# A change to a kernel

A Trainium2 kernel in raw Bass. Each change is traced through the code before it is run; then its result is given, and at the end why.

## The inputs

From the reference program:

~~~python
kernel_name = 'mk_lm_tower_d1_tok_ids512_r4_9d927a'
~~~

The reference program's inputs, by name, type and shape:

~~~text
x: int32 [2, 2048]
L0_tok_weight: float32 [64, 128]
L0_tok_end_ids: int32 [2]
L0_attn_Wq: float32 [8, 16]
L0_attn_Wk: float32 [8, 16]
L0_attn_Wv: float32 [8, 16, 16]
L0_attn_Wm: float32 [128, 128]
L0_ffn_ln_g: float32 [128]
L0_ffn_ln_b: float32 [128]
L0_ffn_w_r: float32 [8, 128]
L0_ffn_b_r: float32 [8]
L0_ffn_W1: float32 [8, 128, 512]
L0_ffn_b1: float32 [8, 512]
L0_ffn_W2: float32 [8, 512, 128]
L0_ffn_b2: float32 [8, 128]
~~~

## The kernel

This version passes the check below. Parts that the changes do not touch are left out, as marked.

~~~python
from contextlib import ExitStack
import numpy as np
import concourse.bass as bass
from concourse import mybir
F32 = mybir.dt.float32
F32R = mybir.dt.float32r
BF16 = mybir.dt.bfloat16
I32 = mybir.dt.int32
ALU = mybir.AluOpType
ACT = mybir.ActivationFunctionType
AX = mybir.AxisListType
P = 128
B, T, D = 2, 2048, 128
SYM = 64
STATES = 3
CLS = STATES * SYM
ROWS = B * CLS
NT = ROWS // P
H, HD = 8, 16
PAIRS = H // 2
E, DH = 8, 512
FT = DH // P
J = T // P
EPS = 1e-5
HALF = 64
GRP = 32
BIG = 1e18
BANK = 512
HT = 2 * B
R_HEAD, R_LOW, R_SQ, R_MAX, R_PEN = 8, 2, 3, 5, 16
def build(nc, x, weight, end_ids, columns, wv, wm, b_r, w1, ffn_columns, b2, w2, out):
    ctx = ExitStack()
    with ctx:
        def sb(name, shape, dt=F32):
            return ctx.enter_context(nc.sbuf_tensor(name, shape, dt))
        def sem(name):
            return ctx.enter_context(nc.semaphore(name))
        ps = ctx.enter_context(nc.psum_tensor("ps", [P, 8, BANK], F32))
# ... lines 39 to 54 left out
        ident = sb("ident", [P, P])
        ident_r = sb("ident_r", [P, P], F32R)
        iota_part = sb("iota_part", [P, 1])
# ... lines 58 to 61 left out
        hot_id = sb("hot_id", [P, HT])
        before = sb("before", [P, E, E])
        neg_half = sb("neg_half", [P, NT])
        one_col = sb("one_col", [P, 1])
        sels = sb("sels", [P, 4, P], BF16)
        sel_k, sel_q, sel_n, sel_kind = (sels[:, a] for a in range(4))
        bases = sb("bases", [P, CLS + P + 4], BF16)
        base_k, base_n, pick = bases[:, 0:CLS], bases[:, CLS:CLS + P], bases[:, CLS + P:]
# ... lines 70 to 73 left out
        warm = sb("warm", [P, 1])
# ... lines 75 to 83 left out
        cls = sb("cls", [P, B, J])
        total_row = sb("total_row", [B, P])
        total_none = sb("total_none", [B, P])
        carry_row = sb("carry_row", [B, P + 1])
# ... lines 88 to 90 left out
        cls_row = sb("cls_row", [B * J, P], BF16)
# ... lines 92 to 94 left out
        end_hot = sb("end_hot", [SYM, 4])
# ... lines 96 to 101 left out
        xn_t = sb("xn_t", [P, 2 * P])
# ... lines 103 to 106 left out
        wk_rows = sb("wk_rows", [P, PAIRS, GRP])
        wq_rows = sb("wq_rows", [P, PAIRS, GRP])
        wv_diag = sb("wv_diag", [P, 2, H, HD])
        k_sq = sb("k_sq", [P, CLS])
        k_val = sb("k_val", [P, CLS])
        k_part = sb("k_part", [P, CLS])
        keys = sb("keys", [P, STATES, 2, SYM], F32R)
        tab = sb("tab", [P, NT, 2, D], F32R)
        k_high, q_high = (tab[:].rearrange("p t k d -> p (t k d)")[:, a:a + CLS] for a in (0, CLS))
# ... lines 116 to 118 left out
        max_pad = sb("max_pad", [P, NT, PAIRS, GRP], F32R)
        prob = sb("prob", [P, NT, PAIRS, STATES, P])
        early = prob[:].rearrange("p t g s q -> p (t g s q)").bitcast(BF16)
        hot_code = early[:, 0:B * J * GRP].rearrange("p (k r) -> p k r", k=B * J)
# ... lines 123 to 138 left out
        base = sb("base", [P, NT, D])
# ... lines 140 to 150 left out
        gate_t = sb("gate_t", [E, ROWS])
        hid = sb("hid", [P, 2, FT, ROWS])
        acc = sb("acc", [P, NT, D])
# ... lines 154 to 162 left out
        clsdram_out = sem("clsdram_out")
        clsall_in = sem("clsall_in")
        y_out = sem("y_out")
# ... lines 166 to 171 stand in the diff
        identr_ready = sem("identr_ready")
        iota_ready = sem("iota_ready")
        iotasym_ready = sem("iotasym_ready")
# ... lines 175 to 177 left out
        before_ready = sem("before_ready")
# ... lines 179 to 188 left out
        carrycol_ready = sem("carrycol_ready")
# ... lines 190 to 194 left out
        cls_ready = sem("cls_ready")
        hot_ready = sem("hot_ready")
        krow_done = sem("krow_done")
        qrow_done = sem("qrow_done")
        v_done = sem("v_done")
        ksq_ready = sem("ksq_ready")
        kval_ready = sem("kval_ready")
        khigh_ready = sem("khigh_ready")
# ... lines 203 to 211 left out
        vnum_ready = sem("vnum_ready")
        vden_ready = sem("vden_ready")
        clsrow_done = sem("clsrow_done")
        clsrow_ready = sem("clsrow_ready")
        coef_ready = sem("coef_ready")
        u_ready = sem("u_ready")
        hotid_ready = sem("hotid_ready")
        score_done = sem("score_done")
        negmax_ready = sem("negmax_ready")
# ... lines 221 to 224 left out
        prob_ready = sem("prob_ready")
        den_done = sem("den_done")
        num_done = sem("num_done")
        rden_ready = sem("rden_ready")
        headst_ready = sem("headst_ready")
# ... lines 230 to 240 left out
        base_ready = sem("base_ready")
# ... lines 242 to 247 left out
        lead_ready = sem("lead_ready")
        tanh_ready = sem("tanh_ready")
        gate_ready = sem("gate_ready")
# ... lines 251 to 257 stand in the diff
        hot_out = sem("hot_out")
        y_done = sem("y_done")
# ... lines 260 to 279 stand in the diff
            sp.dma_start(x_i[:], x.rearrange("b (p j) -> p b j", p=P)).then_inc(x_in, 16)
            sp.dma_start(emb[:], weight).then_inc(emb_in, 16)
            def load_w1(e):
# ... lines 283 to 286 left out
            for dst, src in ((wm_sb[:], wm), (br_row[:], b_r.to_broadcast([P, E])), (ffn_cols[:], ffn_columns),
                             (b2_rows[:], b2)):
                sp.dma_start(dst, src).then_inc(small_in, 16)
# ... lines 290 to 312 left out
        def _(pool):
# ... lines 314 to 320 left out
            G = nc.gpsimd
# ... lines 322 to 328 left out
            G.affine_select(out=ident[:], in_=ident[:], compare_op=ALU.not_equal, fill=1.0,
                            base=0, pattern=[[-1, P]], channel_multiplier=1).then_inc(ident_ready, 1)
            G.iota(iota_part[:], pattern=[[0, 1]], base=0, channel_multiplier=1, **loose).then_inc(ident_ready, 1)
            G.iota(iota_row[:], pattern=[[1, SYM]], base=0, channel_multiplier=0, **loose).then_inc(iota_ready, 1)
            G.iota(iota_state[:], pattern=[[1, STATES]], base=0, channel_multiplier=0, **loose).then_inc(iota_ready, 1)
            step(G.affine_select(out=head_mask[:], in_=head_mask[:], compare_op=ALU.is_ge, fill=0.0,
                                 base=0, pattern=[[-HD, H]], channel_multiplier=1))
            G.affine_select(out=half_mask[:, 0:1], in_=half_mask[:, 0:1], compare_op=ALU.is_ge, fill=0.0,
                            base=HALF - 1, pattern=[[0, 1]], channel_multiplier=-1).then_inc(mask_ready, 1)
            G.affine_select(out=half_mask[:, 1:2], in_=half_mask[:, 1:2], compare_op=ALU.is_ge, fill=0.0,
                            base=-HALF, pattern=[[0, 1]], channel_multiplier=1).then_inc(mask_ready, 1)
            settle()
            G.affine_select(out=head_mask[:], in_=head_mask[:], compare_op=ALU.is_ge, fill=0.0,
# ... lines 342 to 349 stand in the diff
                dst = rows[:].rearrange("p g (m r) -> p g m r", r=R_HEAD)[:, :, 0:2, 0:parts]
                G.tensor_scalar(dst, pairs.unsqueeze(3).to_broadcast([P, PAIRS, 2, parts]), column, factor, ALU.mult,
                                ALU.mult).then_inc(wrows_ready, 1)
            def root(k, i):
                pool.wait_ge(var_ready, i)
                G.tensor_tensor(rstd[:, k, 0:2] if k else rstd[:, 0], var[:, k, 0:2] if k else var[:, 0],
                                neg_half[:, 0:2] if k else neg_half[:], ALU.pow).then_inc(rstd_ready, 1)
            def low_w1(e):
                pool.wait_ge(w1hi_ready, e)
                G.tensor_tensor(w1_lo[:, e], w1_f[:, e], w1_hi[:, e].bitcast(F32), ALU.subtract).then_inc(w1lo_ready, 1)
            head_rows(wk_rows, wk_col, 5, 0.5)
            head_rows(wq_rows, wq_col, 3, 1.0)
            root(1, 1)
            pool.wait_ge(wv_in, 16)
            for m in range(2):
                G.tensor_tensor(wv_diag[:, m, m::2], wv_rows[:].unsqueeze(1).to_broadcast([P, PAIRS, HD]),
                                head_mask[:, m::2].unsqueeze(2).to_broadcast([P, PAIRS, HD]), ALU.mult).then_inc(diag_ready, 1)
            root(0, 2)
            pool.wait_ge(rstd_ready, 2)
            G.tensor_scalar(base_scale[:], rstd[:, 0], 1.0, None, ALU.add).then_inc(coef_ready, 1)
            step(G.tensor_tensor(base_prod[:], mv[:, :, 0], rstd[:, 0], ALU.mult))
# ... lines 371 to 382 stand in the diff
                    G.tensor_tensor(rstd3[:, i, k:k + 1], var3[:, i, k:k + 1], neg_half[:, 0:1],
                                    ALU.pow).then_inc(rstd3_ready, 1)
                pool.wait_ge(rstd3_ready, 2 * i + 2)
                G.tensor_scalar(scale3[:, i:i + 1], rstd3[:, i, 0:1], 1.0, None, ALU.add).then_inc(coef3_ready, 1)
                G.tensor_scalar(shift3[:, i:i + 1], mv3[:, i, 0:1], rstd3[:, i, 0:1], -1.0, ALU.mult,
                                ALU.mult).then_inc(coef3_ready, 1)
            for i in range(NT):
                rows_scale(i)
            for e in range(3, E):
                low_w1(e)
        @block.scalar
        def _(act):
            A = nc.scalar.activation
# ... lines 396 to 433 stand in the diff
            A(count[:], ps[:, BK_CNT, SYM:SYM + B * STATES], ACT.Copy).then_inc(count_ready, 1)
            def residual_base(i):
                src = ps[:, BK_REST, 0:D] if i == 2 else ps[:, BK_H0, i * D:(i + 1) * D]
                A(u_h0[:, i], src, ACT.Identity, scale=base_scale[:, i:i + 1],
                  bias=base_shift[:, i:i + 1]).then_inc(u_ready, 1)
            def weigh_values(b):
                for s in range(STATES):
                    c = b * STATES + s
                    A(v_num[:, b, s].rearrange("p g n -> p (g n)"), ps[:, BK_V, s * D:(s + 1) * D], ACT.Copy,
                      scale=count[:, c:c + 1]).then_inc(vnum_ready, 1)
# ... lines 444 to 454 stand in the diff
                A(hn_hi[:, tile_cols(i)], ps[:, BK_HNT, 0:P], ACT.Identity, scale=g_col, bias=b_col).then_inc(hnhi_ready, 1)
            def base_rows(i):
                act.wait_ge(coef3_ready, 2 * i + 2)
                act.wait_ge(hn_ready, i + 1)
                A(base[:, i], ps[:, BK_ATT[i], 0:P], ACT.Identity, scale=scale3[:, i:i + 1],
                  bias=shift3[:, i:i + 1]).then_inc(base_ready, 1)
            def first_gelu(i):
                act.wait_ge(first_done, i + 1)
                for f in range(FT):
                    A(hid[:, 0, f, tile_cols(i)], ps[:, BK_FIRST[i], f * P:(f + 1) * P], ACT.Gelu,
                      bias=b1_col[:, 0, f:f + 1]).then_inc(gelu_ready, 1)
            act.wait_ge(coef_ready, 2)
            for i in range(NT):
                residual_base(i)
            act.wait_ge(v_done, 1)
# ... lines 470 to 491 stand in the diff
            for e in range(1, E):
                if e == 2:
                    act.wait_ge(lead_ready, 1)
                    A(tanh[:], lead[:], ACT.Tanh).then_inc(tanh_ready, 1)
                for f in range(FT):
# ... lines 497 to 500 left out
                    A(hid[:, e % 2, f], ps[:, BK_UP[f], 0:ROWS], ACT.Gelu, bias=b1_col[:, e, f:f + 1]).then_inc(gelu_ready, 1)
# ... lines 502 to 506 left out
            for g in range(Y_GROUPS):
                act.wait_ge(y_done, g + 1)
                A(y[:, g * 2 // J, g * 2 % J:g * 2 % J + 2],
                  ps[:, BK_Y[g % 8], :].rearrange("p (j k d) -> p j k d", j=2, k=2)[:, :, 0], ACT.Copy).then_inc(y_hi, 1)
        @block.vector
        def _(dve):
# ... lines 513 to 515 left out
                n += 1
                ins.then_inc(dve_step, 1)
# ... lines 518 to 555 stand in the diff
            for s, k in ((1, 1), (2, 0)):
                step(V.tensor_scalar(end_hot[:, s:s + 1], iota_part[0:SYM], ends_f[0:SYM, k:k + 1], 1.5,
                                     ALU.is_equal, ALU.mult))
            settle()
            blocks = [SYM, 4, SYM]
            V.tensor_tensor(gather[:], ident[0:SYM, 0:SYM].unsqueeze(1).to_broadcast(blocks),
                            end_hot[:].unsqueeze(2).to_broadcast(blocks), ALU.add).then_inc(gather_ready, 1)
            dve.wait_ge(x_in, 16)
            step(V.tensor_scalar(code0[:], x_i[:], ends_f[:, 0:1], 2.0, ALU.is_equal, ALU.mult))
# ... lines 565 to 590 left out
            V.tensor_tensor_scan(carry_row[:, 0:P][:, ::-1], total_none[:, ::-1], total_row[:, ::-1], 0.0,
                                 ALU.mult, ALU.add).then_inc(carry_ready, 1)
            hot_symbols(J // 2, J)
            dve.wait_ge(rstd_ready, 1)
            for i in range(2):
                V.tensor_scalar(xn[:, i], ps[:, BK_H0, i * D:(i + 1) * D], mv[:, i, 0:1], rstd[:, 1, i:i + 1], ALU.subtract,
                                ALU.mult).then_inc(xn_ready, 1)
            dve.wait_ge(carrycol_ready, 1)
            for b in range(B):
                step(V.tensor_tensor_scan(final[:, b, ::-1], no_end[:, b, ::-1], code[:, b, ::-1],
                                          carry[:, b:b + 1], ALU.mult, ALU.add))
            settle()
# ... lines 603 to 608 stand in the diff
                                state[:, b].unsqueeze(2).to_broadcast(mine), iota_state[:].unsqueeze(1).to_broadcast(mine),
                                ALU.is_equal).then_inc(hot_ready, 1)
            hot_symbols(J, 2 * J)
            V.scalar_tensor_tensor(out=cls[:].rearrange("p b j -> p (b j)"), in0=state[:].rearrange("p b j -> p (b j)"),
                                   scalar=float(SYM), in1=x_b[:], op0=ALU.mult, op1=ALU.add).then_inc(cls_ready, 1)
# ... lines 614 to 618 left out
            V.tensor_scalar(var[:, 0], mv[:, :, 1], EPS, None, ALU.add).then_inc(var_ready, 1)
# ... lines 620 to 632 left out
            for m in range(2):
                V.scalar_tensor_tensor(out=keys[:, :, m], in0=ps[:, BK_ROW, m * SYM:(m + 1) * SYM].unsqueeze(1)
                                       .to_broadcast([P, STATES, SYM]), scalar=0.0,
                                       in1=k_part[:].rearrange("p (s c) -> p s c", s=STATES), op0=ALU.is_equal,
                                       op1=ALU.mult).then_inc(keys_ready, 1)
            def maxima(i):
                for k in (0, 1):
                    dve.wait_ge(score_done, 2 * i + k + 1)
                    V.tensor_reduce(neg_max[:, i, 2 * k:2 * k + 2],
                                    ps[:, BK_SCORE + 2 * k:BK_SCORE + 2 * k + 2, 0:ROWS].rearrange("p g (m n) -> p g m n", m=2),
                                    AX.X, ALU.max, negate=True).then_inc(negmax_ready, 1)
                dve.wait_ge(negmax_ready, 2 * i + 2)
                parts = max_pad[:, i, :, 0:2 * R_HEAD].rearrange("p g (m r) -> p g m r", r=R_HEAD)
                V.tensor_copy(parts[:, :, :, R_MAX], neg_max[:, i]).then_inc(pad_ready, 1)
# ... lines 647 to 655 stand in the diff
            def moments(i):
                dve.wait_ge(att_done, i + 1)
                step(V.bn_stats(stats3[:, i], ps[:, BK_ATT[i], 0:P]))
# ... lines 659 to 661 left out
                V.tensor_scalar(var3[:, i, 1:2], mv3[:, i, 1:2], 1.0 + EPS, EPS * EPS, ALU.mult, ALU.add).then_inc(var3_ready, 1)
                V.tensor_scalar(var3[:, i, 0:1], mv3[:, i, 1:2], EPS, None, ALU.add).then_inc(var3_ready, 1)
            def double_norm(i):
                dve.wait_ge(rstd3_ready, 2 * i + 1)
                V.tensor_scalar(hn[:, i], ps[:, BK_ATT[i], 0:P], mv3[:, i, 0:1], rstd3[:, i, 1:2], ALU.subtract,
                                ALU.mult).then_inc(hn_ready, 1)
            def low_rows(i):
                dve.wait_ge(hnt_ready, i + 1)
                dve.wait_ge(hnhi_ready, i + 1)
                V.tensor_tensor(hn_lo[:, tile_cols(i)], hn_t[:, tile_cols(i)], hn_hi[:, tile_cols(i)].bitcast(F32),
# ... lines 672 to 681 stand in the diff
            moments(2)
            low_rows(0)
            low_rows(1)
            double_norm(2)
# ... lines 686 to 688 left out
            V.tensor_tensor(logit[:], ps[:, BK_LOGIT, 0:NT * E].rearrange("p (t e) -> p t e", t=NT),
                            br_row[:].unsqueeze(1).to_broadcast([P, NT, E]), ALU.add).then_inc(logit_ready, 1)
            dve.wait_ge(logit_ready, 1)
            dve.wait_ge(before_ready, 1)
            pairs = [P, NT, E, E]
            other = logit[:].unsqueeze(2).to_broadcast(pairs)
            own = logit[:].unsqueeze(3).to_broadcast(pairs)
# ... lines 696 to 702 left out
            step(V.tensor_reduce(rank[:], above[:], AX.X, ALU.add))
# ... lines 704 to 706 left out
            step(V.tensor_tensor(picked[:], chosen[:], logit[:], ALU.mult))
            settle()
            step(V.tensor_reduce(pair_sum[:, :, 0], picked[:], AX.X, ALU.add))
            settle()
            V.scalar_tensor_tensor(out=lead[:], in0=pair_sum[:].to_broadcast([P, NT, E]), scalar=-0.5, in1=logit[:], op0=ALU.mult,
                                   op1=ALU.add).then_inc(lead_ready, 1)
            dve.wait_ge(tanh_ready, 1)
# ... lines 714 to 733 stand in the diff
                    dve.wait_ge(clsall_in, 16)
                    dve.wait_ge(hotid_ready, 6)
# ... lines 736 to 753 stand in the diff
                V.tensor_tensor(dst, ps[:, BK_Y[g % 8], :].rearrange("p (j k d) -> p j k d", j=2, k=2)[:, :, 1], dst,
                                ALU.add).then_inc(y_ready, 1)
        @block.tensor
        def _(pe):
            M = nc.tensor.matmul
            pe.wait_ge(fill_ready, FILLS)
            M(ps[:, BK_CNT, 0:4], sel_kind, pick, start=True, stop=True).then_inc(kind_done, 1)
            M(ps[:, BK_KEYS, 0:CLS], sel_k, base_k, start=True, stop=False)
            M(ps[:, BK_QUER, 0:CLS], sel_q[0:1], base_k[0:1], start=True, stop=False)
# ... lines 763 to 765 left out
            for i, c in ((0, slice(0, P)), (1, slice(P, 2 * P))):
                mm = M(ps[:, BK_H0, i * D:(i + 1) * D], gathered[:, c], emb[:], start=True, stop=True)
            mm.then_inc(h0_done, 1)
            pe.wait_ge(total_ready, B)
            nc.tensor.transpose(ps[0:B, BK_ROW, 0:P], local[:, :, 0], ident[:]).then_inc(total_done, 1)
            M(ps[:, BK_REST, 0:D], gathered[:, HALF:HALF + P], emb[:], start=True, stop=True).then_inc(h0_done, 1)
            pe.wait_ge(carry_ready, 1)
            nc.tensor.transpose(ps[:, BK_ROW, 0:B], carry_row[:, 1:P + 1], ident[0:B, 0:B]).then_inc(carry_done, 1)
            for i in range(2):
                pe.wait_ge(xn_ready, i + 1)
                xt = nc.tensor.transpose(ps[:, BK_XNT, i * P:(i + 1) * P], xn[:, i], ident[:])
            xt.then_inc(xnt_done, 1)
            pe.wait_ge(xnt_ready, 1)
# ... lines 779 to 789 stand in the diff
            pe.wait_ge(kind_ready, 2)
# ... lines 791 to 797 stand in the diff
            counted = cnt2[:].rearrange("k m c -> k (m c)")
# ... lines 799 to 804 stand in the diff
                    mm = M(ps[m * HALF:(m + 1) * HALF, BK_V, s * D:(s + 1) * D], xn_t[:, s * SYM:(s + 1) * SYM],
                           wv_diag[:, m].rearrange("p h e -> p (h e)"), start=True, stop=True)
            mm.then_inc(v_done, 1)
# ... lines 808 to 813 stand in the diff
                    pe.wait_ge(negmax_ready, 2 * i + k - 1)
                for g in (2 * k, 2 * k + 1):
                    mm = M(ps[:, BK_SCORE + g, 0:ROWS], quer[group(g), tile_cols(i)],
                           keys[group(g)].rearrange("p s m c -> p m s c"), start=True, stop=True)
                mm.then_inc(score_done, 1)
            def turn_rest(i):
# ... lines 820 to 824 left out
                M(ps[:, BK_MAXT, 0:P], ident_r[:], quer[:, tile_cols(i)], start=True, stop=False)
            def turn_maxima(i):
                pe.wait_ge(pad_ready, 2 * (i + 1))
                M(ps[:, BK_MAXT, 0:P], max_pad[:, i].rearrange("p g r -> p (g r)"), ident_r[:], start=False,
                  stop=True).then_inc(maxt_done, 1)
            def arguments(i, pairs):
                pe.wait_ge(querm_ready, i + 1)
                for g in pairs:
# ... lines 833 to 842 stand in the diff
                return ((0, 0, P),) if i == 0 else ((1, 0, P),) if i == 2 else ((0, 0, HALF), (1, HALF, P))
            def denominators(i):
# ... lines 845 to 853 stand in the diff
                        for g in range(PAIRS):
                            mm = M(ps[group(g), BK_DEN[i], a:z], shared, prob[:, i, g, s, a:z],
# ... lines 856 to 865 stand in the diff
                            mm = M(ps[group(g), BK_NUM[i], a:z], v_num[:, b, s, g], prob[:, i, g, s, a:z],
                                   start=(s == 0), stop=(s == STATES - 1))
                mm.then_inc(num_done, 1)
            def output(i):
# ... lines 870 to 878 stand in the diff
            def turn_rows(i):
                pe.wait_ge(hn_ready, i + 1)
                if i == 0:
                    pe.wait_ge(prob_ready, NT * PAIRS)
                else:
                    pe.wait_ge(hnhi_ready, i)
                nc.tensor.transpose(ps[:, BK_HNT, 0:P], hn[:, i], ident[:]).then_inc(hnt_done, 1)
            def route(i):
                pe.wait_ge(hnt_ready, i + 1)
                if i == 0:
                    pe.wait_ge(headst_ready, 2)
                M(ps[:, BK_LOGIT, i * E:(i + 1) * E], hn_t[:, tile_cols(i)], wr_t, start=True, stop=True).then_inc(logit_done, 1)
# ... lines 891 to 896 stand in the diff
                    mm = M(ps[:, BK_FIRST[i], f * P:(f + 1) * P], w1_f[:, 0, f * P:(f + 1) * P], hn_t[:, tile_cols(i)],
                           start=True, stop=True)
                mm.then_inc(first_done, 1)
            def gelus(e, f):
                return NT * FT + (e - 1) * FT + f + 1 if e else NT * FT
            def up(e):
                pe.wait_ge(w1lo_ready, e)
                if e == 1:
                    pe.wait_ge(hnhi_ready, NT)
                for f in range(FT):
                    c = slice(f * P, (f + 1) * P)
                    dst = ps[:, BK_UP[f], 0:ROWS]
                    if e == 1:
                        pe.wait_ge(gelu_ready, (2 * FT, 2 * FT, 2 * FT, 3 * FT)[f])
                        if f == 1:
                            pe.wait_ge(base_ready, 2)
                        if f == 2:
                            pe.wait_ge(logit_ready, 1)
                    else:
                        pe.wait_ge(gelu_ready, gelus(e - 1, f))
                    M(dst, w1_hi[:, e, c], hn_hi[:], start=True, stop=False)
                    M(dst, w1_lo[:, e, c], hn_hi[:], start=False, stop=False)
                    if e == 1 and f == 0:
                        pe.wait_ge(hnlo_ready, NT)
                    M(dst, w1_hi[:, e, c], hn_lo[:], start=False, stop=True).then_inc(up_done, 1)
            def down(e, tiles):
                pe.wait_ge(w2_in[e], 16)
                if e:
                    pe.wait_ge(gelu_ready, gelus(e, FT - 1))
                if e >= 2:
                    pe.wait_ge(acc_ready, NT * (e - 1))
                for i in tiles:
                    if e == 0:
                        pe.wait_ge(gelu_ready, FT * (i + 1))
                    for f in range(FT):
                        mm = M(ps[:, down_bank(e, i), tile_cols(i)], hid[:, e % 2, f, tile_cols(i)], w2_f[:, e, f],
                               start=(f == 0), stop=(f == FT - 1))
                    mm.then_inc(down_done, 1)
            every = range(NT)
            scores(0, 0)
            scores(0, 1)
            turn_rest(0)
# ... lines 939 to 969 stand in the diff
            turn_rows(2)
            route(2)
            first_up(2)
            down(0, (1,))
# ... lines 974 to 991 stand in the diff
            pe.wait_ge(hot_out, HOT_STEPS)
            for g in range(Y_GROUPS):
                b, j0 = g * 2 // J, g * 2 % J
                pe.wait_ge(tab_ready, 2 if g < Y_GROUPS // 2 else 3)
                if g == 7:
                    pe.wait_ge(acc_ready, NT * E)
# ... lines 998 to 1000 left out
                for k in range(2):
                    dst = ps[:, BK_Y[g % 8], k * 2 * D:(k + 1) * 2 * D]
                    for m, (t, i) in enumerate((whole, shared)):
                        mm = M(dst, hot[:, t, j0 + k], tab[:, i].rearrange("p k d -> p (k d)"), start=(m == 0), stop=(m == 1))
# ... lines 1005 to 1032 left out
~~~

## The check

Each version is built for the chip and then run in the instruction-level simulator with its race detector on. The run must end, and the outputs must be finite and agree with the reference within bounds. A version can fail by a data race, a semaphore race, a deadlock, NaN or inf, wrong values, a read of memory that it has not written, or a refusal by the build. The simulator fills memory that was never written with NaN and refuses most reads of bytes that still belong to an earlier tile. The race detector takes semaphore waits and drains, with what follows from them, as order. Queue order serves between TensorE's matmuls and transposes, except in the row-tile case below; on another engine it does not order a compute instruction's write after an earlier compute instruction's read, whatever the distance. It also counts as data races, when nothing orders them, two engines on one PSUM bank and 32-partition quadrant, reads included; two matmuls from different row tiles of one tiling mode into one bank and quadrant; and two Pool instructions in which different Q7 cores both read or both write the same 16 partitions, the cores being counted from each operand's start partition. A wait on an engine's compute instruction covers its earlier compute instructions. Most reads of SBUF or PSUM bytes last written under another tensor's name are refused, padding included.

## Change 1, to the kernel above

~~~diff
--- before.py
+++ after.py
@@ -166,6 +166,7 @@
         pool_step = sem("pool_step")
         dve_step = sem("dve_step")
         zero_ready = sem("zero_ready")
+        clear_ready = sem("clear_ready")
         fill_ready = sem("fill_ready")
         every_ready = sem("every_ready")
         ident_ready = sem("ident_ready")
@@ -251,7 +252,7 @@
         gatet_done = sem("gatet_done")
         gatet_ready = sem("gatet_ready")
         b2_done = sem("b2_done")
-        start_ready = sem("start_ready")
+        bias_ready = sem("bias_ready")
         acc_ready = sem("acc_ready")
         tabhi_ready = sem("tabhi_ready")
         tab_ready = sem("tab_ready")
@@ -260,20 +261,23 @@
         y_hi = sem("y_hi")
         y_ready = sem("y_ready")
         BK_ROW, BK_XNT, BK_QUER, BK_KEYS, BK_V, BK_H0, BK_REST, BK_CNT = range(8)
-        BK_SCORE, BK_ARG, BK_MAXT = 0, (5, 6), 7
-        BK_DEN, BK_NUM, BK_ATT, BK_HNT, BK_LOGIT = (4, 1, 3), (0, 2, 4), (7, 0, 1), 5, 2
-        BK_FIRST, BK_UP, BK_DOWN, BK_B2, BK_GATE = (6, 3, 4), (3, 0, 2, 4), (6, 5), 1, 7
-        BK_LAST, BK_Y = (5, 7, 1), (6, 3, 0, 2, 4, 5, 7, 1)
+        BK_SCORE, BK_ARG, BK_MAXT = 0, (5, 6, 4), 7
+        BK_DEN, BK_NUM, BK_ATT, BK_HNT, BK_LOGIT = (1, 2, 1), (0, 3, 0), (7, 2, 4), 5, 3
+        BK_FIRST, BK_UP, BK_DOWN, BK_B2, BK_GATE = (6, 1, 0), (1, 2, 3, 0), (6, 5), 4, 7
+        BK_LAST, BK_Y = (5, 7, 4), (6, 1, 2, 3, 0, 5, 7, 4)
         HOT_RUN = J // 2
         HOT_STEPS = HT * J // HOT_RUN
         Y_GROUPS = B * J // 2
         OUTPUTS = [(0, 1), (1, 1)] + [(g, 2) for g in range(2, Y_GROUPS - 2, 2)] + [(Y_GROUPS - 2, 1), (Y_GROUPS - 1, 1)]
         SMALL = 4
-        ZEROS, FILLS = 10, 23
+        ZEROS, CLEARS, FILLS = 5, 5, 23
         def tile_cols(i):
             return slice(i * P, (i + 1) * P)
         def down_bank(e, i):
             return BK_LAST[i] if e == E - 1 else BK_DOWN[e % 2]
+        def part(k, sel):
+            groups = sel[GRP * k:GRP * k + 1].rearrange("o (g r) -> o g r", r=GRP)
+            return groups, groups[:, :, 0:2 * R_HEAD].rearrange("o g (m r) -> o g m r", r=R_HEAD)
         block = ctx.enter_context(nc.Block())
         @block.sync
         def _(sp):
@@ -342,8 +346,22 @@
                             base=HD - 1, pattern=[[HD, H]], channel_multiplier=-1).then_inc(mask_ready, 1)
             G.affine_select(out=before[:], in_=before[:], compare_op=ALU.is_gt, fill=0.0, base=0,
                             pattern=[[1, E], [-1, E]], channel_multiplier=0).then_inc(before_ready, 1)
+            for zeros in (hot_code.rearrange("p k r -> p (k r)").bitcast(F32), wk_rows[:], wq_rows[:], wv_diag[:],
+                          max_pad[:].bitcast(F32)):
+                G.memset(zeros, 0.0).then_inc(clear_ready, 1)
+            def fill(dst, value):
+                G.memset(dst, value).then_inc(fill_ready, 1)
+            pool.wait_ge(zero_ready, ZEROS)
+            fill(part(0, sel_kind)[1][:, :, :, R_SQ:R_SQ + 2], 1.0)
+            fill(pick[0:1, 0:1], 1.0)
+            fill(part(0, sel_k)[1][:, :, :, R_MAX:R_MAX + 2], 1.0)
+            fill(base_k[0:1], 1.0)
+            fill(part(0, sel_q)[1][:, :, :, R_SQ:R_SQ + 2], 1.0)
+            fill(part(0, sel_q)[0][:, :, R_PEN:R_PEN + STATES], 1.0)
+            fill(part(0, sel_n)[1][:, :, 1], 1.0)
+            fill(base_n[0:1, 0:SYM], 1.0)
+            pool.wait_ge(clear_ready, CLEARS)
             pool.wait_ge(mask_ready, 3)
-            pool.wait_ge(zero_ready, ZEROS)
             pool.wait_ge(cols_in, 16)
             pairs = head_mask[:].rearrange("p (g m) -> p g m", m=2)
             def head_rows(rows, column, parts, factor):
@@ -371,12 +389,11 @@
             settle()
             G.tensor_scalar(base_shift[:], base_prod[:], -1.0, None, ALU.mult).then_inc(coef_ready, 1)
             low_w1(1)
+            low_w1(2)
             pool.wait_ge(count_ready, 1)
             sixteen = [P, B * STATES, 2, HD]
             G.tensor_tensor(v_den[:], count[:].unsqueeze(2).unsqueeze(3).to_broadcast(sixteen),
                             half_mask[:].unsqueeze(1).unsqueeze(3).to_broadcast(sixteen), ALU.mult).then_inc(vden_ready, 1)
-            pool.wait_ge(score_done, 2 * NT - 1)
-            low_w1(2)
             def rows_scale(i):
                 for k in (1, 0):
                     pool.wait_ge(var3_ready, 2 * i + 2 - k)
@@ -396,38 +413,39 @@
             act.dma_start(ends_i[:], end_ids.to_broadcast([P, 2])).then_inc(end_in, 16)
             act.dma_start(cols[:], columns).then_inc(cols_in, 16)
             act.dma_start(wv_rows[:], wv).then_inc(wv_in, 16)
-            act.wait_ge(ident_ready, 2)
-            A(warm[:], iota_part[:], ACT.Exp, scale=-1.0)
+            act.wait_ge(zero_ready, 1)
+            A(warm[:], one_col[:], ACT.Exp, scale=-1.0)
             act.wait_ge(iota_ready, 1)
             A(iota_sym, iota_row[:].unsqueeze(2).to_broadcast([P, SYM, B * J]), ACT.Copy).then_inc(iotasym_ready, 1)
             act.wait_ge(x_in, 16)
             A(x_b[:], x_i[:].rearrange("p b j -> p (b j)"), ACT.Copy).then_inc(xcast_ready, 1)
             act.wait_ge(kind_done, 1)
             A(kind[:, 0:4], ps[:, BK_CNT, 0:4], ACT.Copy).then_inc(kind_ready, 1)
-            act.wait_ge(zero_ready, ZEROS)
             A(not_sq, ps[:, BK_CNT, 0:1], ACT.Identity, scale=-1.0, bias=one_col[:]).then_inc(kind_ready, 1)
             act.wait_ge(total_done, 1)
             A(total_row[:], ps[0:B, BK_ROW, 0:P], ACT.Copy).then_inc(totalrow_ready, 1)
+            act.wait_ge(ident_ready, 2)
             A(ident_r[:], ident[:], ACT.Copy).then_inc(identr_ready, 1)
             act.wait_ge(carry_done, 1)
             A(carry[:], ps[:, BK_ROW, 0:B], ACT.Copy).then_inc(carrycol_ready, 1)
             act.wait_ge(xnt_done, 1)
             A(xn_t[:], ps[:, BK_XNT, 0:2 * P], ACT.Copy).then_inc(xnt_ready, 1)
-            act.wait_ge(clsrow_done, 1)
-            A(cls_row[:], ps[0:B * J, BK_ROW, 2 * P:3 * P], ACT.Copy).then_inc(clsrow_ready, 1)
             act.wait_ge(krow_done, 1)
             act.wait_ge(kind_ready, 2)
             A(k_sq[:], ps[:, BK_KEYS, 0:CLS], ACT.Square, scale=is_sq).then_inc(ksq_ready, 1)
+            act.wait_ge(kval_ready, 1)
+            A(k_high, k_val[:], ACT.Copy).then_inc(khigh_ready, 1)
             act.wait_ge(counts_done, 1)
             A(cnt2[:], ps[:, BK_CNT, 0:SYM].unsqueeze(1).to_broadcast([P, 2, SYM]), ACT.Copy).then_inc(cnt2_ready, 1)
             act.wait_ge(qrow_done, 1)
             A(q_high, ps[:, BK_QUER, 0:CLS], ACT.Copy).then_inc(qhigh_ready, 1)
-            act.wait_ge(kval_ready, 1)
-            A(k_high, k_val[:], ACT.Copy).then_inc(khigh_ready, 1)
+            act.wait_ge(clsrow_done, 1)
+            A(cls_row[:], ps[0:B * J, BK_XNT, 2 * P:3 * P], ACT.Copy).then_inc(clsrow_ready, 1)
             def high_w1(e):
                 act.wait_ge(w1_in[e], 16)
                 A(w1_hi[:, e], w1_f[:, e], ACT.Copy).then_inc(w1hi_ready, 1)
             high_w1(1)
+            high_w1(2)
             act.wait_ge(quer_ready, 1)
             A(quer[:, CLS:ROWS], quer[:, 0:CLS].bitcast(F32), ACT.Identity, bias=flip).then_inc(quer_ready, 1)
             act.wait_ge(count_done, 1)
@@ -444,11 +462,11 @@
             def take_maxima(i):
                 act.wait_ge(maxt_done, i + 1)
                 A(quer_m[:, tile_cols(i)], ps[:, BK_MAXT, 0:P], ACT.Copy).then_inc(querm_ready, 1)
-            def exps(i):
-                for g in range(PAIRS):
+            def exps(i, pairs):
+                for g in pairs:
                     n = i * PAIRS + g
                     act.wait_ge(arg_done, n + 1)
-                    A(prob[:, i, g].rearrange("p s q -> p (s q)"), ps[:, BK_ARG[n % 2], 0:ROWS], ACT.Exp).then_inc(prob_ready, 1)
+                    A(prob[:, i, g].rearrange("p s q -> p (s q)"), ps[:, BK_ARG[n % 3], 0:ROWS], ACT.Exp).then_inc(prob_ready, 1)
             def take_rows(i):
                 act.wait_ge(hnt_done, i + 1)
                 A(hn_t[:, tile_cols(i)], ps[:, BK_HNT, 0:P], ACT.Identity, scale=g_col, bias=b_col).then_inc(hnt_ready, 1)
@@ -470,22 +488,23 @@
             act.wait_ge(count_ready, 1)
             weigh_values(0)
             weigh_values(1)
-            high_w1(2)
             take_maxima(0)
-            exps(0)
+            exps(0, (0, 1, 2))
             take_maxima(1)
-            exps(1)
+            exps(0, (3,))
+            exps(1, (0, 1, 2))
             take_maxima(2)
-            exps(2)
+            exps(1, (3,))
+            exps(2, range(PAIRS))
             A(warm2[:], iota_part[:], ACT.Gelu)
             act.wait_ge(small_in, 16 * SMALL)
             take_rows(0)
             first_gelu(0)
+            take_rows(1)
             base_rows(0)
-            take_rows(1)
             first_gelu(1)
+            take_rows(2)
             base_rows(1)
-            take_rows(2)
             first_gelu(2)
             base_rows(2)
             high_w1(3)
@@ -518,38 +537,32 @@
             def settle():
                 dve.wait_ge(dve_step, n)
             V = nc.vector
-            for zeros in (sels[:].rearrange("p a q -> p (a q)").bitcast(F32), bases[:].bitcast(F32),
-                          hot_code.rearrange("p k r -> p (k r)").bitcast(F32), wk_rows[:], wq_rows[:], wv_diag[:], end_hot[:],
-                          carry_row[:, P:P + 1], max_pad[:].bitcast(F32)):
+            V.memset(one_col[:], 1.0).then_inc(zero_ready, 1)
+            for zeros in (sels[:].rearrange("p a q -> p (a q)").bitcast(F32), bases[:].bitcast(F32), end_hot[:],
+                          carry_row[:, P:P + 1]):
                 V.memset(zeros, 0.0).then_inc(zero_ready, 1)
-            V.memset(one_col[:], 1.0).then_inc(zero_ready, 1)
             dve.wait_ge(zero_ready, ZEROS)
             def fill(dst, value):
                 V.memset(dst, value).then_inc(fill_ready, 1)
-            def part(k, sel):
-                groups = sel[GRP * k:GRP * k + 1].rearrange("o (g r) -> o g r", r=GRP)
-                return groups, groups[:, :, 0:2 * R_HEAD].rearrange("o g (m r) -> o g m r", r=R_HEAD)
-            fill(part(0, sel_kind)[1][:, :, :, R_SQ:R_SQ + 2], 1.0)
             fill(part(1, sel_kind)[1][:, :, :, R_LOW:R_LOW + 3:2], -1.0)
             fill(part(2, sel_kind)[1][:, :, :, 1:2], -1.0)
             fill(part(3, sel_kind)[0][:, :, R_PEN:R_PEN + STATES], -1.0)
             fill(part(3, sel_kind)[0][:, :, R_PEN + STATES:R_PEN + 2 * STATES], 1.0)
-            for k in range(4):
+            for k in range(1, 4):
                 fill(pick[GRP * k:GRP * k + 1, k:k + 1], 1.0)
-            fill(part(0, sel_k)[1][:, :, :, R_MAX:R_MAX + 2], 1.0)
-            fill(base_k[0:1], 1.0)
             for s in range(STATES):
                 fill(part(1 + s, sel_k)[0][:, :, R_PEN + s:R_PEN + s + STATES + 1:STATES], 1.0)
                 fill(base_k[GRP * (1 + s):GRP * (1 + s) + 1, s * SYM:(s + 1) * SYM], -BIG)
-            fill(part(0, sel_q)[1][:, :, :, R_SQ:R_SQ + 2], 1.0)
-            fill(part(0, sel_q)[0][:, :, R_PEN:R_PEN + STATES], 1.0)
-            for m in range(2):
-                fill(part(m, sel_n)[1][:, :, 1 - m], 1.0)
-                fill(base_n[GRP * m:GRP * m + 1, m * SYM:(m + 1) * SYM], 1.0)
+            fill(part(1, sel_n)[1][:, :, 0], 1.0)
+            fill(base_n[GRP:GRP + 1, SYM:2 * SYM], 1.0)
             dve.wait_ge(ident_ready, 2)
             step(V.tensor_reduce(every32[:], ident[:].rearrange("p (g r) -> p r g", r=GRP), AX.X, ALU.add))
             settle()
             V.tensor_copy(spread32[:], every32[:].unsqueeze(1).to_broadcast([P, PAIRS, GRP])).then_inc(every_ready, 1)
+            for t, a, z, own, first in ((0, 0, P, 1, 0), (1, 0, HALF, 1, P), (1, HALF, P, 0, -1), (2, 0, HALF, 0, -1),
+                                        (2, HALF, P, 1, -HALF), (3, 0, P, 1, HALF)):
+                V.tensor_scalar(hot_id[a:z, t:t + 1], iota_part[a:z], float(own), float(first), ALU.mult,
+                                ALU.add).then_inc(hotid_ready, 1)
             dve.wait_ge(end_in, 16)
             step(V.tensor_copy(ends_f[:], ends_i[:]))
             settle()
@@ -603,6 +616,7 @@
             step(V.tensor_tensor(state[:], final[:], no_end[:], ALU.mult))
             settle()
             dve.wait_ge(iota_ready, 2)
+            dve.wait_ge(clear_ready, CLEARS)
             for b in range(B):
                 mine = [P, J, STATES]
                 V.tensor_tensor(hot_code[:, b * J:(b + 1) * J, R_PEN + b * STATES:R_PEN + (b + 1) * STATES],
@@ -647,9 +661,10 @@
                 dve.wait_ge(pad_ready, 2 * i + 1)
                 V.tensor_tensor(parts[:, :, :, R_MAX + 1], neg_max[:, i], parts[:, :, :, R_MAX].bitcast(F32),
                                 ALU.subtract).then_inc(pad_ready, 1)
-            def normalise(i):
+            def invert(i):
                 dve.wait_ge(den_done, i + 1)
                 V.reciprocal(rden[:, i], ps[:, BK_DEN[i], 0:P]).then_inc(rden_ready, 1)
+            def normalise(i):
                 dve.wait_ge(rden_ready, i + 1)
                 dve.wait_ge(num_done, i + 1)
                 V.tensor_tensor(heads_t[:, i], ps[:, BK_NUM[i], 0:P], rden[:, i], ALU.mult).then_inc(headst_ready, 1)
@@ -672,10 +687,13 @@
                                 ALU.subtract).then_inc(hnlo_ready, 1)
             for i in range(NT):
                 maxima(i)
+            invert(0)
             normalise(0)
             moments(0)
+            double_norm(0)
+            invert(1)
             normalise(1)
-            double_norm(0)
+            invert(2)
             moments(1)
             normalise(2)
             double_norm(1)
@@ -714,20 +732,30 @@
             step(V.tensor_scalar(half_gate[:], tanh[:], 1.0, 0.5, ALU.add, ALU.mult))
             settle()
             V.tensor_tensor(gate[:], half_gate[:], chosen[:], ALU.mult).then_inc(gate_ready, 1)
-            dve.wait_ge(gatet_done, 1)
-            V.tensor_copy(gate_t[:], ps[0:E, BK_GATE, 0:ROWS]).then_inc(gatet_ready, 1)
-            dve.wait_ge(b2_done, 1)
-            dve.wait_ge(base_ready, NT)
-            V.tensor_tensor(acc[:], ps[:, BK_B2, 0:ROWS].rearrange("p (t d) -> p t d", t=NT), base[:], ALU.add).then_inc(start_ready, 1)
             def add_expert(e):
                 for i in range(NT):
                     if e == 0:
-                        dve.wait_ge(start_ready, 1)
+                        dve.wait_ge(base_ready, NT)
+                        dve.wait_ge(gate_ready, 1)
                     else:
                         dve.wait_ge(acc_ready, NT * (e - 1) + i + 1)
+                    if e == 2:
+                        dve.wait_ge(bias_ready, 1)
                     dve.wait_ge(down_done, NT * e + i + 1 if e == E - 1 else NT * (e + 1))
                     V.scalar_tensor_tensor(out=acc[:, i], in0=ps[:, down_bank(e, i), tile_cols(i)], scalar=gate[:, i, e:e + 1],
-                                           in1=acc[:, i], op0=ALU.mult, op1=ALU.add).then_inc(acc_ready, 1)
+                                           in1=acc[:, i] if e else base[:, i], op0=ALU.mult, op1=ALU.add).then_inc(acc_ready, 1)
+                    if e == E - 1:
+                        low_table(i)
+            def low_table(i):
+                dve.wait_ge(tabhi_ready, i + 1)
+                V.tensor_tensor(tab[:, i, 1], acc[:, i], tab[:, i, 0].bitcast(F32), ALU.subtract).then_inc(tab_ready, 1)
+            def output_bias():
+                dve.wait_ge(gatet_done, 1)
+                V.tensor_copy(gate_t[:], ps[0:E, BK_GATE, 0:ROWS]).then_inc(gatet_ready, 1)
+            def add_bias():
+                dve.wait_ge(b2_done, 1)
+                dve.wait_ge(acc_ready, 2 * NT)
+                V.tensor_tensor(acc[:], ps[:, BK_B2, 0:ROWS].rearrange("p (t d) -> p t d", t=NT), acc[:], ALU.add).then_inc(bias_ready, 1)
             def one_hot(g):
                 t, j = g // (J // HOT_RUN), g % (J // HOT_RUN) * HOT_RUN
                 if g == 0:
@@ -736,18 +764,15 @@
                 k = t // 2 * J + j
                 V.tensor_scalar(hot[:, t, j:j + HOT_RUN], cls_all[:, k:k + HOT_RUN],
                                 hot_id[:, t:t + 1], None, ALU.is_equal).then_inc(hot_out, 1)
-            for t, a, z, own, first in ((0, 0, P, 1, 0), (1, 0, HALF, 1, P), (1, HALF, P, 0, -1), (2, 0, HALF, 0, -1),
-                                        (2, HALF, P, 1, -HALF), (3, 0, P, 1, HALF)):
-                V.tensor_scalar(hot_id[a:z, t:t + 1], iota_part[a:z], float(own), float(first), ALU.mult,
-                                ALU.add).then_inc(hotid_ready, 1)
             for e in range(E):
                 add_expert(e)
+                if e == 0:
+                    output_bias()
+                if e == 1:
+                    add_bias()
                 if e < 4:
                     one_hot(2 * e)
                     one_hot(2 * e + 1)
-            for i in range(NT):
-                dve.wait_ge(tabhi_ready, i + 1)
-                V.tensor_tensor(tab[:, i, 1], acc[:, i], tab[:, i, 0].bitcast(F32), ALU.subtract).then_inc(tab_ready, 1)
             for g in range(Y_GROUPS):
                 dve.wait_ge(y_hi, g + 1)
                 dst = y[:, g * 2 // J, g * 2 % J:g * 2 % J + 2]
@@ -779,11 +804,6 @@
             pe.wait_ge(wrows_ready, 2)
             M(ps[:, BK_KEYS, 0:CLS], wk_rows[:].rearrange("p g r -> p (g r)"), xn_t[:, 0:CLS], start=False,
               stop=True).then_inc(krow_done, 1)
-            M(ps[:, BK_QUER, 0:CLS], wq_rows[:].rearrange("p g r -> p (g r)"), xn_t[:, 0:CLS], start=False,
-              stop=True).then_inc(qrow_done, 1)
-            pe.wait_ge(cls_ready, 1)
-            nc.tensor.transpose(ps[0:B * J, BK_ROW, 2 * P:3 * P], cls[:].rearrange("p b j -> p (b j)"),
-                                ident[:]).then_inc(clsrow_done, 1)
             def group(g):
                 return slice(g * GRP, (g + 1) * GRP)
             pe.wait_ge(hot_ready, 5)
@@ -791,7 +811,9 @@
             for k in range(B * J):
                 mm = M(ps[group(k % 4), BK_CNT, 0:SYM], hot_code[:, k], hot_sym[:, :, k], start=(k < 4), stop=(k >= B * J - 4))
             mm.then_inc(counts_done, 1)
-            pe.wait_ge(clsrow_ready, 1)
+            M(ps[:, BK_QUER, 0:CLS], wq_rows[:].rearrange("p g r -> p (g r)"), xn_t[:, 0:CLS], start=False,
+              stop=True).then_inc(qrow_done, 1)
+            pe.wait_ge(carrycol_ready, 1)
             M(ps[:, BK_ROW, 0:P], sel_n, base_n, start=True, stop=False)
             pe.wait_ge(every_ready, 1)
             pe.wait_ge(cnt2_ready, 1)
@@ -799,6 +821,9 @@
             M(ps[:, BK_ROW, 0:P], spread32[:].rearrange("p g r -> p (g r)"), counted, start=False, stop=True).then_inc(cntx_done, 1)
             M(ps[:, BK_CNT, SYM:SYM + B * STATES], counted, every32[:, R_PEN:R_PEN + B * STATES], start=True,
               stop=True).then_inc(count_done, 1)
+            pe.wait_ge(cls_ready, 1)
+            nc.tensor.transpose(ps[0:B * J, BK_XNT, 2 * P:3 * P], cls[:].rearrange("p b j -> p (b j)"),
+                                ident[:]).then_inc(clsrow_done, 1)
             pe.wait_ge(diag_ready, 2)
             for s in range(STATES):
                 for m in range(2):
@@ -808,6 +833,7 @@
             def scores(i, k):
                 if i == 0:
                     pe.wait_ge(quer_ready, 1)
+                    pe.wait_ge(clsrow_ready, 1)
                     pe.wait_ge(keys_ready, 2)
                 else:
                     pe.wait_ge(quer_ready, 2)
@@ -833,10 +859,12 @@
                     n = i * PAIRS + g
                     if n == 0:
                         pe.wait_ge(u_ready, NT)
-                    if n >= 2:
-                        pe.wait_ge(prob_ready, n - 1)
+                    if n == 2:
+                        pe.wait_ge(vnum_ready, B * STATES)
+                    if n >= 3:
+                        pe.wait_ge(prob_ready, n - 2)
                     for s in range(STATES):
-                        mm = M(ps[:, BK_ARG[n % 2], s * P:(s + 1) * P], keys[group(g), s].rearrange("p m c -> p (m c)"),
+                        mm = M(ps[:, BK_ARG[n % 3], s * P:(s + 1) * P], keys[group(g), s].rearrange("p m c -> p (m c)"),
                                quer_m[group(g), tile_cols(i)], start=True, stop=True)
                     mm.then_inc(arg_done, 1)
             def halves(i):
@@ -845,9 +873,9 @@
                 pe.wait_ge(prob_ready, PAIRS * (i + 1))
                 if i == 0:
                     pe.wait_ge(vden_ready, 1)
-                    pe.wait_ge(vnum_ready, B * STATES)
-                if i == 1:
-                    pe.wait_ge(negmax_ready, 2 * NT)
+                pe.wait_ge(negmax_ready, 2 * NT if i else 2 * NT - 1)
+                if i == 2:
+                    pe.wait_ge(rden_ready, 1)
                 for b, a, z in halves(i):
                     for s in range(STATES):
                         shared = v_den[:, b * STATES + s].rearrange("p m e -> p (m e)")
@@ -856,10 +884,8 @@
                                    start=(s == 0), stop=(s == STATES - 1))
                 mm.then_inc(den_done, 1)
             def numerators(i):
-                if i == 0:
-                    pe.wait_ge(negmax_ready, 2 * NT)
                 if i == 2:
-                    pe.wait_ge(rden_ready, 1)
+                    pe.wait_ge(headst_ready, 1)
                 for b, a, z in halves(i):
                     for s in range(STATES):
                         for g in range(PAIRS):
@@ -870,9 +896,10 @@
                 if i == 0:
                     pe.wait_ge(small_in, 16 * SMALL)
                     pe.wait_ge(querm_ready, NT)
+                elif i == 1:
+                    pe.wait_ge(rden_ready, 2)
                 else:
-                    pe.wait_ge(headst_ready, 1)
-                    pe.wait_ge(rden_ready, 2)
+                    pe.wait_ge(prob_ready, NT * PAIRS)
                 M(ps[:, BK_ATT[i], 0:P], ident[:], u_h0[:, i], start=True, stop=False)
                 pe.wait_ge(headst_ready, i + 1)
                 M(ps[:, BK_ATT[i], 0:P], heads_t[:, i], wm_sb[:], start=False, stop=True).then_inc(att_done, 1)
@@ -891,6 +918,8 @@
             def first_up(i):
                 if i == 0:
                     pe.wait_ge(w1_in[0], 16)
+                elif i == 1:
+                    pe.wait_ge(rden_ready, NT)
                 else:
                     pe.wait_ge(headst_ready, NT)
                 for f in range(FT):
@@ -939,31 +968,31 @@
             scores(1, 0)
             scores(1, 1)
             turn_maxima(0)
-            arguments(0, (0, 1))
+            arguments(0, (0, 1, 2))
             scores(2, 0)
-            arguments(0, (2, 3))
+            arguments(0, (3,))
             scores(2, 1)
             turn_rest(1)
             turn_maxima(1)
-            arguments(1, (0, 1))
-            denominators(0)
-            arguments(1, (2, 3))
+            arguments(1, (0, 1, 2))
             turn_rest(2)
             turn_maxima(2)
+            arguments(1, (3,))
+            denominators(0)
             numerators(0)
-            arguments(2, (0, 1))
+            arguments(2, (0, 1, 2))
+            output(0)
+            arguments(2, (3,))
             denominators(1)
-            arguments(2, (2, 3))
             numerators(1)
-            output(0)
+            turn_rows(0)
             denominators(2)
+            output(1)
             numerators(2)
-            turn_rows(0)
-            output(1)
             route(0)
             first_up(0)
+            output(2)
             turn_rows(1)
-            output(2)
             route(1)
             first_up(1)
             down(0, (0,))
@@ -974,18 +1003,20 @@
             up(1)
             down(0, (2,))
             up(2)
+            down(1, every)
             pe.wait_ge(gate_ready, 1)
             pe.wait_ge(base_ready, 1)
             for i in range(NT):
                 mm = nc.tensor.transpose(ps[0:E, BK_GATE, tile_cols(i)], gate[:, i], ident[:])
             mm.then_inc(gatet_done, 1)
-            down(1, every)
+            up(3)
             pe.wait_ge(gatet_ready, 1)
             pe.wait_ge(base_ready, NT)
             for i in range(NT):
                 mm = M(ps[:, BK_B2, tile_cols(i)], gate_t[:, tile_cols(i)], b2_rows[:], start=True, stop=True)
             mm.then_inc(b2_done, 1)
-            for e in range(3, E):
+            down(2, every)
+            for e in range(4, E):
                 up(e)
                 down(e - 1, every)
             down(E - 1, every)
~~~

### Trace

1. Hunks in order.
   - Semaphores: `clear_ready` is added and `start_ready` becomes `bias_ready`.
   - Bank map: new ARG, DEN, NUM, ATT, LOGIT, FIRST, UP, B2, LAST, Y. `ZEROS` 10→5, `CLEARS`=5, and `part` is hoisted.
   - Pool: five clears and eight fills join; `low_w1(2)` moves up.
   - ACT: `warm` reads `one_col`; `ZEROS` wait dropped; `ident_ready`, `k_high`, `cls_row` and `high_w1(2)` move; `exps` is split over three ARG banks; `take_rows` precedes `base_rows`.
   - DVE: fewer memsets, earlier `hot_id`, `invert` split from `normalise`, the bias added after expert 1, `low_table` inside the last expert.
   - PE: `qrow` after counts, class transpose to bank 1, new attention and expert order and waits.

2. Setup counts. DVE's `zero_ready` increments are `one_col`, `sels`, `bases`, `end_hot`, `carry_row`: 5. Pool's `clear_ready` increments are `hot_code`, `wk_rows`, `wq_rows`, `wv_diag`, `max_pad`: 5. Fills: Pool 8; DVE 4 (`sel_kind`) + 3 (`pick`) + 6 (states) + 2 (`sel_n`, `base_n`) = 15. The sum is 23, which PE needs in full, so no subset can meet its wait.

3. Fill contents and order. The old m=0 fills were `part(0, sel_n)[1][:, :, 1]` and `base_n[0:1, 0:SYM]`; Pool now has both. DVE keeps the m=1 pair. Pool writes only partition 0 here and DVE partitions 32, 64, 96, so no bytes are shared. Both wait `zero_ready` 5 first. The Pool fills all start at partition 0, in SBUF, legal for GpSimd.

4. Clears against later writers. `wk_rows`, `wq_rows` and `wv_diag` are written by Pool after `pool.wait_ge(clear_ready, CLEARS)`. DVE's `hot_code` writes follow its own `dve.wait_ge(clear_ready, CLEARS)`, and the `max_pad` writes come later on DVE. No stale clear can land over data.

5. ACT without the `ZEROS` wait. Could `one_col` be unwritten at `not_sq`? It is now DVE's first memset, and `act.wait_ge(zero_ready, 1)` stands above; increments come from one in-order engine. `ident_r` and `warm2` follow `ident_ready` 2. DVE's early `hot_id` also follows it, and each operand pair starts at 0 or 64 alike.

6. Banks 0 and 1 during setup. `M(ps[:, BK_ROW, 0:P], sel_n...` formerly relied on `clsrow_ready`; now `carrycol_ready` 1 covers ACT's reads of bank 0. The class transpose goes to bank 1 columns 256:384; ACT's read of XNT is closed by `xnt_ready`. ACT's `cls_row` read is closed by `pe.wait_ge(clsrow_ready, 1)` in `scores` before scores enter bank 1.

7. Setup cycle check. ACT: `k_sq`, wait `kval_ready`, `k_high`, wait `counts_done`, wait `qrow_done`, wait `clsrow_done`. PE: krow, counts, qrow, ROW matmuls (the second after `cnt2_ready`), count, class transpose. These agree. One dependency is on DVE code left out: `k_val` must not wait for `qhigh_ready` or `cntx_done`. Printed data needs only `k_sq`, `not_sq` and KEYS for it; the lines themselves are left out, so this stays a residual risk. `high_w1(2)` needs a load into its own slice; SP's order is left out too.

8. ARG rotation: n=0,1,2 use banks 5,6,4. Banks 5,6 are freed by `u_ready` 3, bank 4 (V) by `vnum_ready` 6 at n=2. At n=3, bank 5 needs exp 0: wait is prob 1. At n=7, bank 6 needs exp 4: wait is prob 5. At n=11, bank 4 needs exp 8: wait is prob 9. n=0 and n=3 are different row tiles in one bank, but exp 0 waited for `arg_done` 1, so the prob wait orders them.

9. Order of exps. PE: args 0–2, 3, `turn_maxima(1)`, args 4–6, `turn_maxima(2)`, arg 7. ACT: exps 0–2, `take_maxima(1)`, exp 3, exps 4–6, `take_maxima(2)`, exp 7. Arg 6 waits for prob 4 = exp 3, whose arg is already issued. `take_maxima(2)` follows exp 6; PE issues maxima 2 without needing arg 7. No cycle.

10. Denominators and numerators.
   - den(0) bank 1 and num(0) bank 0: `negmax_ready` 5 means scores(2,0) has been read.
   - den(1) bank 2, num(1) bank 3: `negmax_ready` 6.
   - den(2) bank 1: `rden_ready` 1, after `invert(0)`.
   - num(2) bank 0: `headst_ready` 1, after `normalise(0)`.
   - `v_num` is covered by the earlier `vnum_ready` wait on PE.

11. Attention banks. output(0) in 7 waits `querm_ready` 3. output(1) in 2 waits `rden_ready` 2. output(2) in 4 waits prob 12. HNT bank 5 and FIRST[0] bank 6 follow `prob_ready` 12 in `turn_rows(0)`. LOGIT bank 3 waits `headst_ready` 2 (NUM[1] read). FIRST[1] bank 1 waits `rden_ready` 3; FIRST[2] bank 0 waits `headst_ready` 3.

12. DVE against PE there. DVE: invert0, normalise0, moments0, double_norm0, invert1, normalise1, invert2, moments1, normalise2. PE issues den1 and num1 before `turn_rows(0)`, and den2 before output(1). `invert(2)` needs den2, which waits for `rden_ready` 1, `negmax_ready` 6 and prob 12 and stands behind `turn_rows(0)`, whose `hn_ready` 1 comes from double_norm0. `moments(1)` needs output(1), whose `headst_ready` 2 precedes `invert(2)`. num2 precedes output(2). This closes.

13. ACT `take_rows(1)` before `base_rows(0)`: PE's `turn_rows(1)` needs `hn_ready` 2 and `hnhi_ready` 1, neither needing base 0. `take_rows(2)` likewise needs no base. Concurrent readers of an ATT bank are ordered by `act.wait_ge(hn_ready, i + 1)`.

14. up(1): bank 1 waits gelu 8, bank 2 `base_ready` 2, bank 3 `logit_ready`, bank 0 gelu 12. Each matches the last reader. DOWN[1] bank 5 is free by `hnhi_ready` 3. The gate transpose in 7 waits `base_ready` 1; B2 in 4 waits `base_ready` 3.

15. Bias. `add_expert(0)` uses `base[:, i]` after `base_ready` 3 and `gate_ready`, and acc_ready reaches 3; `output_bias` then meets `gatet_done`, issued after down(1). After expert 1, acc_ready is 6, `add_bias` waits 6 and `b2_done`. b2 waits `gatet_ready`, already issued by DVE. down(2) needs acc 3, and expert 2 waits `bias_ready`. Bias is added exactly once, and down(2) stands after b2, so no cycle. up(3) depends on gelu of expert 2, which needs `lead_ready`, earlier on DVE.

16. Last expert. down(7): bank 5 freed by acc 18, bank 7 by `gatet_ready`, bank 4 by acc 18 after the bias. `low_table(0)` waits `tabhi_ready` 1 between acc tiles. If ACT awaited all 24, this would stall. ACT's table lines are left out; the counter is per tile (`i + 1`), which fits per-tile waits.

17. Y banks: 6 was read by expert 6; 1, 2, 3, 0 by gelus waited on in down(7); 5 and 7 by acc tiles 0 and 1, before `tab_ready` 2; 4 waits acc 24 at g=7. The Trainium skill's PSUM page says two engines in one bank and quadrant raise an error; every pair here is ordered.

18. No printed fault was found. The riskiest access is the three-bank ARG reuse, closed by `pe.wait_ge(prob_ready, n - 2)` with the `vnum_ready` wait. The remaining doubt is deadlock through left-out DVE and ACT lines (steps 7 and 16). The forecast is a pass.

Verdict before the run: it passes the check (chance of passing: 82 in 100).

### Result

The version passed the check.

## Why change 1 passed

A near version failed with a data race:

~~~text
RaceCondition: Serialization hazard (Pool instruction with Q7 core 2 writing SBUF partitions 32-47 then Pool instruction with Q7 core 0 writing SBUF partitions 32-47): the earlier instruction is Pool instruction #19 and engine Pool is only synchronized with Pool instructions through #15 when the current instruction issues; two Q7 cores both reading, or both writing, the same 16 SBUF partitions at the same time can corrupt data and hang the Pool engine (seen on trn2 hardware). Make the Pool engine wait for the earlier instruction's completion before it issues the current one.
Earlier instruction:
[cut]
~~~

From that version to this one (the hunks that bear on the fault; 5 others are left out):

~~~diff
--- before.py
+++ after.py
@@ -343,27 +347,19 @@
             G.affine_select(out=before[:], in_=before[:], compare_op=ALU.is_gt, fill=0.0, base=0,
                             pattern=[[1, E], [-1, E]], channel_multiplier=0).then_inc(before_ready, 1)
-            pool.wait_ge(zero_ready, ZEROS)
+            for zeros in (hot_code.rearrange("p k r -> p (k r)").bitcast(F32), wk_rows[:], wq_rows[:], wv_diag[:],
+                          max_pad[:].bitcast(F32)):
+                G.memset(zeros, 0.0).then_inc(clear_ready, 1)
             def fill(dst, value):
                 G.memset(dst, value).then_inc(fill_ready, 1)
-            def part(k, sel):
-                groups = sel[GRP * k:GRP * k + 1].rearrange("o (g r) -> o g r", r=GRP)
-                return groups, groups[:, :, 0:2 * R_HEAD].rearrange("o g (m r) -> o g m r", r=R_HEAD)
+            pool.wait_ge(zero_ready, ZEROS)
             fill(part(0, sel_kind)[1][:, :, :, R_SQ:R_SQ + 2], 1.0)
-            fill(part(1, sel_kind)[1][:, :, :, R_LOW:R_LOW + 3:2], -1.0)
-            fill(part(2, sel_kind)[1][:, :, :, 1:2], -1.0)
-            fill(part(3, sel_kind)[0][:, :, R_PEN:R_PEN + STATES], -1.0)
-            fill(part(3, sel_kind)[0][:, :, R_PEN + STATES:R_PEN + 2 * STATES], 1.0)
-            for k in range(4):
-                fill(pick[GRP * k:GRP * k + 1, k:k + 1], 1.0)
+            fill(pick[0:1, 0:1], 1.0)
             fill(part(0, sel_k)[1][:, :, :, R_MAX:R_MAX + 2], 1.0)
             fill(base_k[0:1], 1.0)
-            for s in range(STATES):
-                fill(part(1 + s, sel_k)[0][:, :, R_PEN + s:R_PEN + s + STATES + 1:STATES], 1.0)
-                fill(base_k[GRP * (1 + s):GRP * (1 + s) + 1, s * SYM:(s + 1) * SYM], -BIG)
             fill(part(0, sel_q)[1][:, :, :, R_SQ:R_SQ + 2], 1.0)
             fill(part(0, sel_q)[0][:, :, R_PEN:R_PEN + STATES], 1.0)
-            for m in range(2):
-                fill(part(m, sel_n)[1][:, :, 1 - m], 1.0)
-                fill(base_n[GRP * m:GRP * m + 1, m * SYM:(m + 1) * SYM], 1.0)
+            fill(part(0, sel_n)[1][:, :, 1], 1.0)
+            fill(base_n[0:1, 0:SYM], 1.0)
+            pool.wait_ge(clear_ready, CLEARS)
             pool.wait_ge(mask_ready, 3)
             pool.wait_ge(cols_in, 16)
@@ -544,8 +539,21 @@
             V = nc.vector
             V.memset(one_col[:], 1.0).then_inc(zero_ready, 1)
-            for zeros in (sels[:].rearrange("p a q -> p (a q)").bitcast(F32), bases[:].bitcast(F32),
-                          hot_code.rearrange("p k r -> p (k r)").bitcast(F32), wk_rows[:], wq_rows[:], wv_diag[:], end_hot[:],
-                          carry_row[:, P:P + 1], max_pad[:].bitcast(F32)):
+            for zeros in (sels[:].rearrange("p a q -> p (a q)").bitcast(F32), bases[:].bitcast(F32), end_hot[:],
+                          carry_row[:, P:P + 1]):
                 V.memset(zeros, 0.0).then_inc(zero_ready, 1)
+            dve.wait_ge(zero_ready, ZEROS)
+            def fill(dst, value):
+                V.memset(dst, value).then_inc(fill_ready, 1)
+            fill(part(1, sel_kind)[1][:, :, :, R_LOW:R_LOW + 3:2], -1.0)
+            fill(part(2, sel_kind)[1][:, :, :, 1:2], -1.0)
+            fill(part(3, sel_kind)[0][:, :, R_PEN:R_PEN + STATES], -1.0)
+            fill(part(3, sel_kind)[0][:, :, R_PEN + STATES:R_PEN + 2 * STATES], 1.0)
+            for k in range(1, 4):
+                fill(pick[GRP * k:GRP * k + 1, k:k + 1], 1.0)
+            for s in range(STATES):
+                fill(part(1 + s, sel_k)[0][:, :, R_PEN + s:R_PEN + s + STATES + 1:STATES], 1.0)
+                fill(base_k[GRP * (1 + s):GRP * (1 + s) + 1, s * SYM:(s + 1) * SYM], -BIG)
+            fill(part(1, sel_n)[1][:, :, 0], 1.0)
+            fill(base_n[GRP:GRP + 1, SYM:2 * SYM], 1.0)
             dve.wait_ge(ident_ready, 2)
             step(V.tensor_reduce(every32[:], ident[:].rearrange("p (g r) -> p r g", r=GRP), AX.X, ALU.add))
~~~

The riskiest place is the set of fills moved to Pool. In the passing version every Pool fill covers partition 0 only: `part(0, ...)` selects `sel[0:1]`, and the others are `pick[0:1, 0:1]`, `base_k[0:1]` and `base_n[0:1, 0:SYM]`. Fills starting at partition 32, 64 or 96 stay on DVE.

The near version put all 23 fills on Pool, `part(1, sel_kind)`, `part(2, sel_kind)` and the later rows included. Its message names Q7 core 2 writing partitions 32-47, then Q7 core 0 writing the same ones, with Pool synchronized only through #15 while the earlier instruction is #19. Cores are counted from the operand's start partition. A full-height operation starting at 0 gives 32-47 to core 2; a fill starting at 32 gives them to core 0. The later instruction is therefore likely `fill(part(1, sel_kind)...)`, and the earlier one likely a preceding full-height Pool write such as `before`; the pair is cut.

Here a fill at partition 0 uses core 0 on partitions that core 0 also owns in the full-height operations and the five new clears, so no two cores write one group. The deciding rule comes from the message and the check's text. `clear_ready` orders the clears before their later writers.

On a chip. No chip run of this version is shown, and a pass in the simulator leaves that open.

The trace in hindsight. The forecast was right. Step 3 came nearest to deciding it: "Pool writes only partition 0 here" is the protecting fact, but it was used for shared bytes between Pool and DVE and legality, and the Q7 core rule was not tested.

Step 10 holds up on a recount: "den(1) bank 2, num(1) bank 3: `negmax_ready` 6." `BK_DEN` is (1, 2, 1) and `BK_NUM` is (0, 3, 0), so the banks are right, and `2 * NT` is 6. In step 8, "at n=2" and the waits prob 1, 5 and 9 recount correctly. 

Steps 7 and 16 rested on left-out DVE, ACT and SP lines; the pass settles their deadlock doubts in the simulator.

To carry over. When memsets move to Pool, compare each operand's start partition with those of neighbouring unwaited Pool instructions: a start of 32 beside a full-height write gives the same 16 partitions to different Q7 cores.
